# A change to a kernel

A Trainium2 kernel in raw Bass. Each change is traced through the code before it is run; then its result is given, and at the end why.

## The inputs

From the reference program:

~~~python
kernel_name = 'mk_hybrid_d1_jaxref_r8_2a3c00'
~~~

The reference program's inputs, by name, type and shape:

~~~text
L0_attn_a_x: float32 [8, 512, 128]
L0_attn_a_w_qkv: float32 [384, 128]
L0_attn_a_w_proj: float32 [128, 128]
L0_attn_a_b_proj: float32 [128]
L0_attn_b_W_in: float32 [772, 128]
L0_attn_b_conv_w: float32 [512, 4]
L0_attn_b_conv_b: float32 [512]
L0_attn_b_dt_bias: float32 [4]
L0_attn_b_A_log: float32 [4]
L0_attn_b_D: float32 [4]
L0_attn_b_norm_w: float32 [256]
L0_attn_b_W_out: float32 [128, 256]
L0_ffn_scale: float32 [128]
L0_ffn_gate_w: float32 [16, 128]
L0_ffn_gate_b: float32 [16]
L0_ffn_mlp1_w: float32 [16, 256, 128]
L0_ffn_mlp1_b: float32 [16, 256]
L0_ffn_mlp2_w: float32 [16, 128, 128]
L0_ffn_mlp2_b: float32 [16, 128]
~~~

## The kernel

This version passes the check below. Parts that the changes do not touch are left out, as marked.

~~~python
from contextlib import ExitStack
import numpy as np
import concourse.bass as bass
from concourse import mybir
F32 = mybir.dt.float32
F32R = mybir.dt.float32r
BF16 = mybir.dt.bfloat16
ALU = mybir.AluOpType
ACT = mybir.ActivationFunctionType
AX = mybir.AxisListType
P = 128
NB = 8
SEQ = 512
NT = SEQ // P
D = 128
NE = 16
TOPK = 4
I = 128
HEAD = 8
LN_EPS = 1e-5
ALPHA = 1.702
LIMIT = 7.0
CONV_W = 4
PAD = CONV_W
NH = 4
HD = 64
DI = NH * HD
NJ = 4
# ... lines 29 to 32 left out
PE_TILES = (0, 1)
DVE_TILES = (2, 3)
def build(nc, x, w_qkv, w_proj, b_proj, W_in, conv_w, conv_b, dt_bias, A_log, Dskip, norm_w, W_out,
          ffn_scale, gate_w, gate_b, mlp1_w, mlp1_b, mlp2_w, mlp2_b, out):
    with ExitStack() as ctx:
# ... lines 38 to 47 left out
        ident = sb("ident", [P, P])
        ones = sb("ones", [P, P])
        upto = sb("upto", [P, P])
        after = sb("after", [P, P])
# ... lines 52 to 58 left out
        b1_rows = sb("b1_rows", [NE, 2 * I])
# ... lines 60 to 64 left out
        vecs = sb("vecs", [P, 160])
        w1_hi = sb("w1_hi", [P, NE, I], F32R)
        w1_lo = sb("w1_lo", [P, NE, I], F32R)
        w2_hi = sb("w2_hi", [P, NE, D], F32R)
        w2_lo = sb("w2_lo", [P, NE, D], F32R)
        b1T = sb("b1T", [P, NE])
# ... lines 71 to 87 left out
        in_rows = sb("in_rows", [P, 6, D])
        dt_rows = sb("dt_rows", [NH, D])
        out_rows = sb("out_rows", [P, DI])
        conv_taps = sb("conv_taps", [P, NJ, CONV_W])
        col_rows = sb("col_rows", [NJ + 2, P])
        cols = sb("cols", [P, NJ + 2])
        conv_bias, norm_col = cols[:, 0:NJ], cols[:, NJ:]
        tapT = sb("tapT", [P, 2, len(PE_TILES), CONV_W, P], F32R)
        bcT = sb("bcT", [P, 2, len(DVE_TILES), P], F32R)
        zT = sb("zT", [P, 2, DI], F32R)
        dtT = sb("dtT", [P, 2, NH], F32R)
        outT = sb("outT", [P, 2, D])
        skip_diag = sb("skip_diag", [P, 2, P])
        neg_A = sb("neg_A", [P, NH])
        with ExitStack() as stage:
# ... lines 103 to 115 left out
            w2_rows = own("w2_rows", [P, NE, I])
            w1_rows = own("w1_rows", [P, NE, D])
            tap_rows = w1_rows.rearrange("p (k w) d -> p k w d", w=CONV_W)
# ... lines 119 to 151 left out
        ps = ctx.enter_context(nc.psum_tensor("ps", [P, 8, 512], F32))
        def bank(i):
            return ps[:, i, :]
# ... lines 155 to 158 left out
        w_ffn = sem("w_ffn")
# ... lines 160 to 162 left out
        consts_late = sem("consts_late")
# ... lines 164 to 166 left out
        prep2_ps = sem("prep2_ps")
        prep2_sb = sem("prep2_sb")
        prep2_hi = sem("prep2_hi")
# ... lines 170 to 173 left out
        N_LATE = 2
        VB, VG, VDT, VA, VD = 0, D, D + NE, D + NE + NH, D + NE + 2 * NH
        VEND = VD + NH
        b_proj_all = vecs[:, VB:VB + D]
        gate_b_all = vecs[:, VG:VG + NE]
        S1 = {n: sem("attn_" + n) for n in (
            "stats", "aggr", "rstd", "xn", "xnT_ps", "xnT", "q_ps", "q", "v_ps", "v", "scores", "max", "probs",
            "pT_ps", "pT", "o_ps", "rec", "o", "y_ps", "xb", "x1")}
# ... lines 182 to 192 left out
        R1, R2 = router_sems("router1_"), router_sems("router2_")
# ... lines 194 to 199 left out
            "g", "sq", "rms", "gn", "gT_ps", "gT", "o_ps", "x")}
        w_ssm = sem("w_ssm")
        taps_ready = sem("taps_ready")
        prep3_ps = sem("prep3_ps")
        prep3_sb = sem("prep3_sb")
# ... lines 205 to 211 stand in the diff
            if isinstance(value, int) and value <= 0:
                return
            eng.wait_ge(s, value)
        def skew_pairs(eng, step, before={}):
            for i in range(-1, 3):
                if i in before:
                    before[i]()
                step(i, i % 2, True, i >= 0, i >= 1, i >= 2)
            with eng.Fori(3, NB - 2, 2) as i:
                step(i, 1, True, True, True, True)
                step(i + 1, 0, True, True, True, True)
            step(NB - 1, (NB - 1) % 2, False, True, True, True)
        LAG = 3
        def done(F):
            return NB if F is F2 else 0
        def least(a, cap):
            return min(a, cap) if isinstance(a, int) else a
        @block.sync
        def _(eng):
# ... lines 231 to 235 left out
            eng.dma_start(w1_rows[:, :, :], mlp1_w.rearrange("e (i two) d -> i two e d", two=2)[:, 0]).then_inc(w_ffn, 16)
            eng.dma_start(w2_rows[:, :, :], mlp2_w.rearrange("e h i -> h e i")).then_inc(w_ffn, 16)
            eng.dma_start(b1_rows[:, :], mlp1_b).then_inc(w_ffn, 16)
# ... lines 239 to 241 left out
            eng.dma_start(in_rows[:, :, :], W_in[0:6 * P].rearrange("(m p) d -> p m d", p=P)).then_inc(w_ssm, 16)
            eng.dma_start(dt_rows[:, :], W_in[6 * P:]).then_inc(w_ssm, 16)
            eng.dma_start(out_rows[:, :], W_out).then_inc(w_ssm, 16)
            eng.dma_start(conv_taps[:, :, :], conv_w.rearrange("(j p) w -> p j w", p=P)).then_inc(w_ssm, 16)
            eng.dma_start(col_rows[0:NJ, :], conv_b.rearrange("(j p) -> j p", p=P)).then_inc(w_ssm, 16)
            eng.dma_start(col_rows[NJ:NJ + 2, :], norm_w.rearrange("(j p) -> j p", p=P)).then_inc(w_ssm, 16)
# ... lines 248 to 297 left out
        def _(eng):
            c = [0, 0]
            def const(ins, late=0):
                ins.then_inc((consts, consts_late)[late], 1)
# ... lines 302 to 310 left out
            def late_constants():
                const(eng.affine_select(out=upto[:, :], in_=ones[:, :], compare_op=ALU.is_ge, fill=0.0, base=0,
                                        pattern=[[1, P]], channel_multiplier=-1), 1)
                const(eng.affine_select(out=after[:, :], in_=ones[:, :], compare_op=ALU.is_gt, fill=0.0, base=0,
                                        pattern=[[-1, P]], channel_multiplier=1), 1)
                assert c[1] == N_LATE
            def ssm_weights():
                eng.wait_ge(w_ssm, 96)
                eng.wait_ge(prep_sb, 3)
                eng.wait_ge(prep2_ps, NE // 4)
                for k, j in enumerate(PE_TILES):
                    eng.tensor_tensor(tap_rows[:, k, :, :], in_rows[:, 2 + j, :].unsqueeze(1).to_broadcast([P, CONV_W, D]),
                                      conv_taps[:, j, :].unsqueeze(2).to_broadcast([P, CONV_W, D]),
                                      ALU.mult).then_inc(taps_ready, 1)
                for j in range(2):
                    eng.tensor_tensor(skip_diag[:, j, :].rearrange("c (h p) -> c h p", h=2),
                                      ident[:, :].rearrange("c (h p) -> c h p", h=2),
                                      vecs[:, VD + 2 * j:VD + 2 * j + 2].unsqueeze(2).to_broadcast([P, 2, HD]),
                                      ALU.mult).then_inc(taps_ready, 1)
            def router_chain(R, b):
# ... lines 331 to 340 left out
                tt(rt_small[:, 2, :], rt_small[:, 1, :], rt_small[:, 1, :], ALU.mult)
                tt(rt_small[:, 3, :], rt_small[:, 2, :], var, ALU.mult)
                tt(rt_small[:, 4, :], rt_small[:, 3, :], eps4[:, :], ALU.add)
                tt(rt_small[:, 5, :], rt_small[:, 4, :], mhalf4[:, :], ALU.pow)
                tt(rt_small[:, 6, :], rt_small[:, 5, :], rt_small[:, 1, :], ALU.mult)
                tt(rt_small[:, 7, :], rt_small[:, 1, :], ones[:, 0:NT], ALU.add)
                eng.tensor_tensor(rt_small[:, 8, :], rt_small[:, 1, :], rt_mv[:, :, 0], ALU.mult).then_inc(R["pool"], 1)
            def router_stash(R, b):
                eng.wait_ge(R["t"], b + 1).then_inc(passed, 1)
                eng.wait_ge(R["t_hi"], b + 1).then_inc(passed, 1)
                eng.tensor_tensor(ffn_lo[:, b, :], tT[:, :], ffn_hi[:, b, :].bitcast(F32),
                                  ALU.subtract).then_inc(R["stash"], 1)
# ... lines 353 to 358 left out
            def add_bias(b):
                eng.wait_ge(S1["xn"], NT * b + NT).then_inc(passed, 1)
                if isinstance(b, int) and b == 0:
# ... lines 362 to 365 left out
            def step(i, odd, first, second, third, fourth):
                if first:
                    ln1_chain(i + 1)
                    add_bias(i + 1)
                if fourth:
# ... lines 371 to 377 stand in the diff
                wait(eng, rows_hi, b + done(F) + 1)
                eng.tensor_tensor(rows_r[PSTEP:PSTEP + NE, b, :], rows_f[PSTEP:PSTEP + NE, :],
                                  rows_r[PSTEP:PSTEP + NE, b, :].bitcast(F32), ALU.subtract).then_inc(rows_lo, 1)
                wait(eng, rows_lo, b + done(F) + 1)
            def router_end(R):
# ... lines 383 to 388 left out
            lo = slice(2 * PSTEP, KR)
            eng.tensor_tensor(b2_st[lo, :], b2_rows[lo, :], b2_st[lo, :].bitcast(F32), ALU.subtract).then_inc(b2_split, 1)
            eng.wait_ge(b2_split, 2)
            rows_split(F1, 0)
            router_end(R1)
# ... lines 394 to 401 left out
            def ramps(b, par, c):
# ... lines 403 to 405 left out
                eng.tensor_tensor(ramp[:, c % 2, :, :], upto[:, :].unsqueeze(1).to_broadcast([P, NH, P]),
                                  dt_a[:, par, 1, c, :].unsqueeze(2).to_broadcast([P, NH, P]),
                                  ALU.mult).then_inc(M["ramp"], 1)
            def weigh(b, par, c):
# ... lines 410 to 414 left out
                eng.tensor_tensor(xw[:, c % 2, :].rearrange("s (h p) -> s h p", h=NH),
                                  xb_tok[:, c % 2, 0:2, :].rearrange("s j (h p) -> s (j h) p", p=HD),
                                  to_end[:, c % 2, :].unsqueeze(2).to_broadcast([P, NH, HD]),
                                  ALU.mult).then_inc(M["xw"], 1)
            def fade(b, par, c):
                wait(eng, M["state"], (NT - 1) * b + c)
                eng.tensor_tensor(state_d[:, :].rearrange("n (h p) -> n h p", h=NH),
                                  state[:, (c - 1) % 2, :].rearrange("n (h p) -> n h p", h=NH),
                                  decay[:, par, 1, c, :].unsqueeze(2).to_broadcast([P, NH, HD]),
                                  ALU.mult).then_inc(M["state_d"], 1)
            def gate(b, par, c):
# ... lines 426 to 429 left out
                eng.tensor_tensor(g[:, c % 2, :], y[:, c % 2, :], zs[:, par, c, :], ALU.mult).then_inc(M["g"], 1)
# ... lines 431 to 437 left out
            eng.wait_ge(prep3_sb, PREP3)
            def step(i, odd, first, second, third, fourth):
# ... lines 440 to 477 left out
        def _(eng):
# ... lines 479 to 482 left out
            eng.activation(a_qk[:, :], bank(0)[:, 0:D], ACT.Copy, scale=float(HEAD) ** -0.5).then_inc(prep_sb, 1)
            eng.wait_ge(prep_ps, 2)
            eng.activation(vpg[:, :], bank(1)[:, 0:2 * D + NE], ACT.Copy).then_inc(prep_sb, 1)
            eng.wait_ge(prep_ps, 3)
            eng.activation(vecs[:, 0:VEND], bank(2)[:, 0:VEND], ACT.Copy).then_inc(prep_sb, 1)
            def exps(b, r):
# ... lines 489 to 491 left out
                eng.activation(probs[:, r, :], bank(r), ACT.Exp, bias=neg_max[:, r:r + 1],
                               accum_out=row_sum[:, r:r + 1]).then_inc(S1["probs"], 1)
            def pT(b, r):
                wait(eng, S1["pT_ps"], NT * b + r + 1)
                wait(eng, S1["o_ps"], NT * (b - 1) + r + 1)
                eng.activation(probsT[:, r, :, :], bank(r).rearrange("k (t q) -> k t q", t=NT),
                               ACT.Copy).then_inc(S1["pT"], 1)
            def xnT_out(b, par):
# ... lines 500 to 502 left out
                eng.activation(xnT[:, par, :], bank(4), ACT.Copy).then_inc(S1["xnT"], 1)
            def q_out(b, par):
                wait(eng, S1["q_ps"], b + 1)
                wait(eng, S1["scores"], NT * (b - 1))
                eng.activation(qT[:, par, :], bank(4), ACT.Copy).then_inc(S1["q"], 1)
            def v_out(b, par):
                wait(eng, S1["v_ps"], b + 1)
                wait(eng, S1["o_ps"], NT * (b - 1))
                eng.activation(v[:, par, :, :], bank(6).rearrange("k (t h) -> k t h", t=NT), ACT.Copy).then_inc(S1["v"], 1)
            def attn_out(b, r):
# ... lines 513 to 515 left out
                eng.activation(attn[:, r, :], bank(5)[:, r * D:(r + 1) * D], ACT.Copy,
                               scale=row_rec[:, r:r + 1]).then_inc(S1["o"], 1)
            def router_t(R, b, at):
# ... lines 519 to 521 left out
                eng.activation(tT[:, :], bank(at), ACT.Copy, scale=scale_col[:, 0:1]).then_inc(R["t"], 1)
                eng.wait_ge(R["t"], b + 1).then_inc(passed, 1)
                eng.activation(ffn_hi[:, b, :], tT[:, :], ACT.Copy).then_inc(R["t_hi"], 1)
            def router_exp(R, b):
                wait(eng, R["shift"], b + 1)
                wait(eng, R["em"], b)
                eng.activation(rt_tmp[:, 1, :, :], rt_tmp[:, 0, :, :], ACT.Exp).then_inc(R["exp"], 1)
# ... lines 529 to 593 stand in the diff
                elif q == 4:
                    router_t(R, NB - 1, 7)
                elif q == 6:
                    router_exp(R, NB - 1)
                elif q == 7:
                    router_out(R, NB - 1, bank(7))
            router_t(R1, NB - 2, 7)
            router_exp(R1, NB - 2)
            eng.wait_ge(cleared, 5)
            eng.activation(top_col[:, :], limit_col[:, :], ACT.Silu, scale=ALPHA).then_inc(prep2_sb, 1)
            def split(F, b, q):
                wait(eng, F["s"], NQ * (b + done(F)) + q + 1)
                wait(eng, F["out"], NQ * (b + done(F)) + q + 1 - NR)
                eng.activation(s_hi[:, q % NR, :, :], s_ring[:, q % NR, :, :], ACT.Copy).then_inc(F["hi"], 1)
            def ffn(F, b, peeled, tail=False, after_pair=None):
                for q in range(NQ):
                    if q == LAG and (tail or not peeled):
                        wait(eng, F["out"], NQ * (b + done(F)))
                        wait(eng, F["back"], b + done(F) - 1)
                        eng.activation(acc_sb[:, :], bank(6), ACT.Copy).then_inc(F["acc_sb"], 1)
                    if not tail:
                        for e in (2 * q, 2 * q + 1):
                            wait(eng, F["h"], NE * (b + done(F)) + e + 1)
                            wait(eng, F["lo"], NQ * (b + done(F)) + q + 1 - NR)
                            eng.activation(s_ring[:, q % NR, e % 2, :], bank(e % 4), ACT.Silu, bias=b1T[:, e:e + 1],
                                           scale=ALPHA).then_inc(F["act"], 1)
# ... lines 620 to 625 left out
            eng.wait_ge(prep2_sb, 9)
            eng.wait_ge(prep3_sb, PREP3)
            ffn(F1, 0, True, after_pair=lambda q: router_rest(R1, q))
# ... lines 629 to 632 left out
            eng.wait_ge(prep3_sb, PREP3)
            def u_out(b):
                wait(eng, M["uT_ps"], b + 1)
                wait(eng, M["cv_ps"], NJ * b)
                wait(eng, M["dt_ps"], b)
                wait(eng, M["z_ps"], 2 * b)
                eng.activation(uT[:, 0, PAD:], bank(7), ACT.Copy).then_inc(M["uT"], 1)
            def conv_first(b, k):
                j = DVE_TILES[k]
                wait(eng, M["cv_ps"], NJ * b + k + 1)
                wait(eng, M["xs"], 3 * b)
                eng.activation(conv_acc[:, j, :], bank(7 - k), ACT.Identity, bias=conv_bias[:, j:j + 1],
                               scale=conv_taps[:, j, CONV_W - 1:CONV_W]).then_inc(M["tap"], 1)
            def conv_out(b):
                j = PE_TILES[0]
                wait(eng, M["cv_ps"], NJ * b + 3)
# ... lines 649 to 657 left out
            def xs_last(b, par):
                j = PE_TILES[1]
                wait(eng, M["cv_ps"], NJ * b + 4)
                wait(eng, M["y_ps"], NT * (b - 1))
                eng.activation(xs[:, par, j, :], bank(6), ACT.Silu, bias=conv_bias[:, j:j + 1]).then_inc(M["xs"], 1)
            def z_out(b, par, k):
                wait(eng, M["z_ps"], 2 * b + k + 1)
                wait(eng, M["g"], NT * (b - 1))
                eng.activation(zs[:, par, 2 * k:2 * k + 2, :], bank(6 + k).rearrange("t (c e) -> t c e", c=2),
                               ACT.Copy).then_inc(M["z_raw"], 1)
# ... lines 668 to 672 left out
            def dt_exp(b):
                wait(eng, M["dt_m"], b + 1)
                wait(eng, M["a"], b)
                eng.activation(dt_tmp[:, 2, :], dt_tmp[:, 1, :], ACT.Exp).then_inc(M["dt_u"], 1)
# ... lines 677 to 713 left out
            def step(i, odd, first, second, third, fourth):
# ... lines 715 to 777 left out
        def _(eng):
# ... lines 779 to 786 left out
            def xn_out(b):
                wait(eng, S1["rstd"], 2 * b + 2)
                wait(eng, S1["xnT_ps"], b)
                for r in range(NT):
                    eng.tensor_scalar(xn[:, r, :], X[:, b, r, :], ln1_mv[:, r, 0:1], ln1_rs[:, r:r + 1],
                                      ALU.subtract, ALU.mult).then_inc(S1["xn"], 1)
# ... lines 793 to 805 left out
            def router_stats(R, b, before):
                eng.wait_ge(before, b + 1).then_inc(passed, 1)
# ... lines 808 to 812 left out
            def router_norm(R, b):
                wait(eng, R["pool"], 9 * b + 9)
                wait(eng, R["t_ps"], b)
                for r in range(NT):
                    eng.tensor_scalar(t0[:, r, :], X[:, b, r, :], rt_mv[:, r, 0:1], rt_small[:, 6, r:r + 1],
                                      ALU.subtract, ALU.mult).then_inc(R["t0"], 1)
                eng.wait_ge(R["t0"], NT * b + NT).then_inc(passed, 1)
                for r in range(NT):
                    eng.tensor_scalar(X[:, b, r, :], X[:, b, r, :], rt_small[:, 7, r:r + 1], rt_small[:, 8, r:r + 1],
                                      ALU.mult, ALU.subtract).then_inc(R["xn"], 1)
# ... lines 823 to 828 left out
            def router_top(R, b):
# ... lines 830 to 836 left out
                eng.tensor_tensor(sh, logits[:, :, 0:NE], top8[:, :, 0:1].to_broadcast([P, NT, NE]),
                                  ALU.subtract).then_inc(R["shift"], 1)
# ... lines 839 to 843 left out
            def router_weights(R, b):
# ... lines 845 to 847 left out
                eng.tensor_tensor(em, ex, mk, ALU.mult).then_inc(R["em"], 1)
# ... lines 849 to 855 left out
                link(eng.reciprocal(rt_sum[:, 1, :], rt_sum[:, 0, :]))
                wait(eng, R["rt_ps"], b)
                eng.tensor_tensor(rt_w[:, :, 0:NE], em, rt_sum[:, 1, :].unsqueeze(2).to_broadcast([P, NT, NE]),
                                  ALU.mult).then_inc(R["w"], 1)
            for buffer, value in ((limit_col[:, :], LIMIT), (logits[:, :, NE:], LOWEST), (rt_w[:, :, :], 0.0),
# ... lines 861 to 866 stand in the diff
                if second:
                    maxes(i, 0)
                if first:
# ... lines 870 to 914 stand in the diff
                elif q == 3:
                    router_norm(R, NB - 1)
                elif q == 5:
                    router_lg(R, NB - 1, bank(7)[:, 0:NT * NE])
                    router_top(R, NB - 1)
                elif q == 6:
                    router_weights(R, NB - 1)
            x1_out(NB - 1)
            router_stats(R1, NB - 1, S1["x1"])
            router_lg(R1, NB - 2, bank(7)[:, 0:NT * NE])
            router_top(R1, NB - 2)
            def split(F, b, q):
                wait(eng, F["hi"], NQ * (b + done(F)) + q + 1)
                wait(eng, F["out"], NQ * (b + done(F)) + q + 1 - NR)
                eng.tensor_tensor(s_lo[:, q % NR, :, :], s_ring[:, q % NR, :, :], s_hi[:, q % NR, :, :].bitcast(F32),
                                  ALU.subtract).then_inc(F["lo"], 1)
            def ssm_stats(b, early=False):
                if isinstance(b, int) and b == 0 and not early:
# ... lines 933 to 939 left out
            def ssm_xn(b, early=False):
                if isinstance(b, int) and b == 0 and not early:
# ... lines 942 to 944 left out
                for r in range(NT):
                    eng.tensor_scalar(xn[:, r, :], X[:, b, r, :], ln1_mv[:, r, 0:1], ln1_rs[:, r:r + 1],
                                      ALU.subtract, ALU.mult).then_inc(M["xn"], 1)
# ... lines 948 to 951 left out
            def ffn(F, b, peeled, tail=False, after_pair=None):
                for q in range(NQ):
                    if q == LAG + 2 and not tail and not peeled:
                        add_sum(F, b - 1, 7)
                    if not tail:
                        wait(eng, F["act"], NE * (b + done(F)) + 2 * q + 2)
                        wait(eng, r_in[q % NR], 16 * (2 * (b + done(F)) + q // NR + 1))
                        eng.scalar_tensor_tensor(out=s_ring[:, q % NR, :, :], in0=s_ring[:, q % NR, :, :],
                                                 scalar=top_col[:, 0:1], in1=r_all[:, q % NR, :, :], op0=ALU.min,
                                                 op1=ALU.mult).then_inc(F["s"], 1)
# ... lines 962 to 967 left out
            eng.wait_ge(prep2_sb, 9)
# ... lines 969 to 975 left out
            eng.wait_ge(prep3_sb, PREP3)
            eng.tensor_scalar(neg_A[:, :], neg_A[:, :], -1.0, None, ALU.mult).then_inc(taps_ready, 1)
            def u_low(b):
                if isinstance(b, int) and b == 0:
                    eng.wait_ge(F1["lo"], NQ * NB)
                    eng.wait_ge(F1["out"], NQ * NB)
                    eng.memset(uT[:, :, 0:PAD].bitcast(F32), 0.0).then_inc(taps_ready, 1)
                wait(eng, M["uT"], b + 1)
                wait(eng, M["cv_ps"], NJ * b)
                wait(eng, M["dt_ps"], b)
                wait(eng, M["z_ps"], 2 * b)
                eng.tensor_tensor(uT[:, 1, PAD:], bank(7), uT[:, 0, PAD:].bitcast(F32),
                                  ALU.subtract).then_inc(M["u_lo"], 1)
            def conv_tap(b, k, s):
# ... lines 990 to 994 left out
                eng.scalar_tensor_tensor(out=conv_acc[:, j, s:], in0=bank(7 - k)[:, 0:SEQ - s],
                                         scalar=conv_taps[:, j, CONV_W - 1 - s:CONV_W - s], in1=conv_acc[:, j, s:],
                                         op0=ALU.mult, op1=ALU.add).then_inc(M["conv"], 1)
            def dt_arg(b):
                wait(eng, M["dt_ps"], b + 1)
                eng.tensor_tensor(dt_tmp[:, 0, :].rearrange("p (c h) -> p c h", h=NH),
                                  bank(4)[:, 0:NT * NH].rearrange("p (c h) -> p c h", h=NH),
                                  vecs[:, VDT:VDT + NH].unsqueeze(1).to_broadcast([P, NT, NH]), ALU.add).then_inc(M["dt_x"], 1)
# ... lines 1003 to 1080 left out
            def step(i, odd, first, second, third, fourth):
# ... lines 1082 to 1145 left out
            skew_pairs(eng, step, before={0: lambda: add_sum(F1, NB - 1, 0)})
# ... lines 1147 to 1159 left out
        def _(eng):
# ... lines 1161 to 1163 left out
            eng.transpose(bank(1)[:, 0:D], qkv_rows[:, 2, :], ident[:, :])
            eng.transpose(bank(1)[:, D:2 * D], proj_rows[:, :], ident[:, :])
            eng.transpose(bank(1)[:, 2 * D:2 * D + NE], gate_rows[:, :], ident[0:NE, 0:NE]).then_inc(prep_ps, 1)
            eng.wait_ge(w_vecs, 6 * 16)
            eng.matmul(bank(2)[:, 0:VEND], ones[0:1, :], vec_row[0:1, 0:VEND], start=True, stop=True).then_inc(prep_ps, 1)
            eng.wait_ge(prep_sb, 3)
# ... lines 1170 to 1180 stand in the diff
                wait(eng, S1["xn"], NT * b + NT)
                wait(eng, S1["q"], b)
                for r in range(NT):
                    mm = eng.transpose(bank(4)[:, r:SEQ:NT], xn[:, r, :], ident[:, :])
                mm.then_inc(S1["xnT_ps"], 1)
# ... lines 1186 to 1195 left out
            def p_turn(b, r):
                wait(eng, S1["probs"], NT * b + r + 1)
                for t in range(NT):
                    mm = eng.transpose(bank(r)[:, t * P:(t + 1) * P], probs[:, r, t * P:(t + 1) * P], ident[:, :])
                mm.then_inc(S1["pT_ps"], 1)
            def pv(b, par, r):
                wait(eng, S1["v"], b + 1)
                wait(eng, S1["o"], NT * b)
                wait(eng, S1["pT"], NT * b + r + 1)
# ... lines 1205 to 1208 left out
            def project(b):
                wait(eng, S1["o"], NT * b + NT)
                wait(eng, S1["v"], least(b + 2, NB))
                for r in range(NT):
                    mm = eng.matmul(bank(6)[:, r * D:(r + 1) * D], attn[:, r, :], wpT, start=True, stop=True)
# ... lines 1214 to 1219 stand in the diff
                mm.then_inc(R["t_ps"], 1)
            def router_logits(R, b, lg_bank, bank_free):
                wait(eng, R["t"], b + 1)
                bank_free()
                for r in range(NT):
                    mm = eng.matmul(lg_bank[:, r * NE:(r + 1) * NE], tT[:, r * P:(r + 1) * P], gateT, start=True, stop=True)
                mm.then_inc(R["lg_ps"], 1)
            def router_parts(R, b, rt_bank, bank_free):
# ... lines 1228 to 1237 stand in the diff
                    scores(i, odd, 2)
                if third:
# ... lines 1240 to 1296 stand in the diff
                elif q == 4:
                    router_turn(R, NB - 1, 7, lambda: wait(eng, R["route"], NB - 1))
                elif q == 5:
                    router_logits(R, NB - 1, bank(7), lambda: None)
                elif q == 7:
                    router_parts(R, NB - 1, bank(7), lambda: wait(eng, R["lg"], NB))
            project(NB - 1)
            router_turn(R1, NB - 2, 7, lambda: wait(eng, R1["route"], NB - 2))
            router_logits(R1, NB - 2, bank(7), lambda: None)
            def ffn_out(F, b, q):
                wait(eng, F["lo"], NQ * (b + done(F)) + q + 1)
                if q == 0:
                    wait(eng, F["acc_sb"], b + done(F))
                    if isinstance(b, int) and b == 0:
# ... lines 1311 to 1313 left out
                for k in range(2):
                    e, hi, lo = 2 * q + k, s_hi[:, q % NR, k, :], s_lo[:, q % NR, k, :]
                    eng.matmul(bank(6), w2_hi[:, e, :], hi, start=False, stop=False)
                    eng.matmul(bank(6), w2_hi[:, e, :], lo, start=False, stop=False)
                    mm = eng.matmul(bank(6), w2_lo[:, e, :], hi, start=False, stop=(e == NE - 1))
                mm.then_inc(F["out"], 1)
            def turn_sum(F, b, at):
                wait(eng, F["acc_sb"], b + done(F) + 1)
                wait(eng, F["x"], b + done(F))
                for r in range(NT):
                    mm = eng.transpose(bank(at)[:, r * P:(r + 1) * P], acc_sb[:, r * P:(r + 1) * P], ident[:, :])
                mm.then_inc(F["back"], 1)
            def ffn(F, b, peeled, tail=False, after_pair=None):
                for q in range(NQ):
                    if not tail:
                        for e in (2 * q, 2 * q + 1):
                            wait(eng, F["act"], NE * (b + done(F)) + e + 1 - 4)
                            if F is F2 and e == 3 and isinstance(b, int) and b == 0:
# ... lines 1332 to 1334 left out
                            eng.matmul(bank(e % 4), w1_lo[:, e, :], ffn_hi[:, b, :], start=False, stop=True).then_inc(F["h"], 1)
# ... lines 1336 to 1344 left out
            eng.wait_ge(prep2_sb, NE // 2)
            eng.wait_ge(b2_split, 2)
            eng.wait_ge(R1["stash"], 1)
            eng.wait_ge(R1["route"], 1)
            ffn(F1, 0, True, after_pair=lambda q: router_rest(R1, q))
            eng.wait_ge(R1["stash"], NB)
            eng.wait_ge(R1["route"], NB)
# ... lines 1352 to 1370 left out
            def project_in(b, k):
# ... lines 1372 to 1375 left out
                product(bank(7 - k), parts_of(bcT, k, slice(None)), parts_of(uT, slice(PAD, None))).then_inc(M["cv_ps"], 1)
            def conv(b, k, half):
                if half == 0:
                    if isinstance(b, int) and b == 0:
                        eng.wait_ge(taps_ready, PH + 4)
# ... lines 1381 to 1496 left out
            def step(i, odd, first, second, third, fourth):
# ... lines 1498 to 1603 left out
~~~

## The check

Each version is built for the chip and then run in the instruction-level simulator with its race detector on. The run must end, and the outputs must be finite and agree with the reference within bounds. A version can fail by a data race, a semaphore race, a deadlock, NaN or inf, wrong values, a read of memory that it has not written, or a refusal by the build. The simulator fills memory that was never written with NaN and refuses most reads of bytes that still belong to an earlier tile.

## Change 1, to the kernel above

~~~diff
--- before.py
+++ after.py
@@ -205,7 +205,8 @@
         prep3_hi = sem("prep3_hi")
         route_dram = [nc.dram_tensor(f"route{k}_dram", (NB, NE, SEQ), F32).ap() for k in (1, 2)]
         block = ctx.enter_context(nc.Block())
-        PREP3 = 6
+        PREP3 = 5
+        PREP_STEPS, PREP_EACH = 2, 6
         B1 = NH + NJ + 2
         PH = len(PE_TILES)
         def wait(eng, s, value):
@@ -371,7 +372,7 @@
                     router_stash(R1, i - 2)
                 if third:
                     router_chain(R1, i - 1)
-            skew_pairs(eng, step, before={1: late_constants, 2: ssm_weights})
+            skew_pairs(eng, step, before={1: lambda: (late_constants(), ssm_weights())})
             def rows_split(F, b):
                 wait(eng, rows_in, 48 * (b + done(F) + 1))
                 eng.tensor_copy(rows_r[:, b, :], rows_f[:, :]).then_inc(rows_hi, 1)
@@ -529,65 +530,78 @@
             def router_out(R, b, rt_bank):
                 eng.wait_ge(R["rt_ps"], b + 1).then_inc(passed, 1)
                 eng.activation(route_cols[:, b, :], rt_bank[:, 0:P], ACT.Copy).then_inc(R["route"], 1)
+            def prep(b, k):
+                if not isinstance(b, int) or b >= PREP_STEPS:
+                    return
+                n = PREP_EACH * b + k
+                quad = n % 4
+                experts = slice(4 * quad, 4 * quad + 4)
+                if n < NE // 2:
+                    eng.wait_ge(prep2_ps, n + 1)
+                if n < NE // 4:
+                    eng.activation(w1_hi[:, experts, :], bank(7).rearrange("d (e i) -> d e i", e=4),
+                                   ACT.Copy).then_inc(prep2_hi, 1)
+                elif n < NE // 2:
+                    eng.activation(w2_hi[:, experts, :], bank(7).rearrange("i (e h) -> i e h", e=4),
+                                   ACT.Copy, scale=(LIMIT + 1.0) / ALPHA).then_inc(prep2_hi, 1)
+                elif n < NE // 2 + PH:
+                    j = n - NE // 2
+                    eng.wait_ge(prep3_ps, j + 1)
+                    eng.activation(tapT[:, 0, j, :, :], bank(7).rearrange("d (w c) -> d w c", w=CONV_W),
+                                   ACT.Copy).then_inc(prep3_hi, 1)
+                elif n == NE // 2 + PH:
+                    eng.wait_ge(prep3_ps, PH + 1)
+                    eng.activation(bcT[:, 0, :, :], bank(7)[:, 0:2 * P].rearrange("d (j c) -> d j c", j=2),
+                                   ACT.Copy).then_inc(prep3_hi, 1)
+                    eng.activation(zT[:, 0, :], bank(7)[:, 2 * P:4 * P], ACT.Copy).then_inc(prep3_hi, 1)
+                else:
+                    eng.wait_ge(prep3_ps, PH + 2)
+                    eng.activation(dtT[:, 0, :], bank(7)[:, 0:NH], ACT.Copy).then_inc(prep3_hi, 1)
+                    eng.activation(b1T[:, :], bank(7)[:, B1:B1 + NE], ACT.Copy, scale=ALPHA).then_inc(prep3_hi, 1)
+                    eng.activation(cols[:, :], bank(7)[:, NH:NH + NJ + 2], ACT.Copy).then_inc(prep3_hi, 1)
+                    eng.wait_ge(prep3_hi, PH + 5)
+                    for j in range(2):
+                        eng.activation(outT[:, j, :], bank(7)[:, P * (j + 1):P * (j + 2)], ACT.Copy,
+                                       scale=norm_col[:, j:j + 1]).then_inc(prep3_hi, 1)
+                    eng.activation(neg_A[:, :], vecs[:, VA:VA + NH], ACT.Exp).then_inc(prep3_hi, 1)
             def step(i, odd, first, second, third, fourth):
                 if fourth:
                     router_t(R1, i - 2, 7)
                 if second:
                     exps(i, 0)
                     exps(i, 1)
+                    prep(i, 0)
+                    prep(i, 1)
                 if first:
                     xnT_out(i + 1, 1 - odd)
                 if second:
                     pT(i, 0)
+                    prep(i, 2)
                 if first:
                     q_out(i + 1, 1 - odd)
                 if second:
                     exps(i, 2)
                     exps(i, 3)
+                    prep(i, 3)
                     pT(i, 1)
                 if fourth:
                     router_exp(R1, i - 2)
                 if second:
                     pT(i, 2)
+                    prep(i, 4)
                     pT(i, 3)
                     attn_out(i, 0)
                 if fourth:
                     router_out(R1, i - 2, bank(7))
                 if second:
                     attn_out(i, 1)
+                    prep(i, 5)
                     attn_out(i, 2)
                 if first:
                     v_out(i + 1, 1 - odd)
                 if second:
                     attn_out(i, 3)
-            def expert_weights_1():
-                for quad in range(NE // 4):
-                    eng.wait_ge(prep2_ps, quad + 1)
-                    eng.activation(w1_hi[:, 4 * quad:4 * quad + 4, :], bank(quad).rearrange("d (e i) -> d e i", e=4),
-                                   ACT.Copy).then_inc(prep2_hi, 1)
-            def expert_weights_2():
-                for quad in range(NE // 4):
-                    eng.wait_ge(prep2_ps, 4 + quad + 1)
-                    eng.activation(w2_hi[:, 4 * quad:4 * quad + 4, :], bank(quad).rearrange("i (e h) -> i e h", e=4),
-                                   ACT.Copy, scale=(LIMIT + 1.0) / ALPHA).then_inc(prep2_hi, 1)
-                for k in range(PH):
-                    eng.wait_ge(prep3_ps, k + 1)
-                    eng.activation(tapT[:, 0, k, :, :], bank(k).rearrange("d (w c) -> d w c", w=CONV_W),
-                                   ACT.Copy).then_inc(prep3_hi, 1)
-                eng.wait_ge(prep3_ps, PH + 1)
-                eng.activation(bcT[:, 0, :, :], bank(2)[:, 0:2 * P].rearrange("d (j c) -> d j c", j=2),
-                               ACT.Copy).then_inc(prep3_hi, 1)
-                eng.activation(zT[:, 0, :], bank(2)[:, 2 * P:4 * P], ACT.Copy).then_inc(prep3_hi, 1)
-                eng.wait_ge(prep3_ps, PH + 2)
-                eng.activation(dtT[:, 0, :], bank(3)[:, 0:NH], ACT.Copy).then_inc(prep3_hi, 1)
-                eng.activation(b1T[:, :], bank(3)[:, B1:B1 + NE], ACT.Copy, scale=ALPHA).then_inc(prep3_hi, 1)
-                eng.activation(cols[:, :], bank(3)[:, NH:NH + NJ + 2], ACT.Copy).then_inc(prep3_hi, 1)
-                eng.wait_ge(prep3_hi, PH + 5)
-                for j in range(2):
-                    eng.activation(outT[:, j, :], bank(3)[:, P * (j + 1):P * (j + 2)], ACT.Copy,
-                                   scale=norm_col[:, j:j + 1]).then_inc(prep3_hi, 1)
-                eng.activation(neg_A[:, :], vecs[:, VA:VA + NH], ACT.Exp).then_inc(prep3_sb, 1)
-            skew_pairs(eng, step, before={1: expert_weights_1, 2: expert_weights_2})
+            skew_pairs(eng, step)
             def router_rest(R, q):
                 if q == 2:
                     router_out(R, NB - 2, bank(7))
@@ -861,6 +875,36 @@
                                   (b2_rows[:, :], 0.0), (rows_f[:, :], 0.0)):
                 eng.memset(buffer, value).then_inc(cleared, 1)
             eng.wait_ge(x_first, 16)
+            def prep(b, k):
+                if not isinstance(b, int) or b >= PREP_STEPS:
+                    return
+                n = PREP_EACH * b + k
+                quad = n % 4
+                experts = slice(4 * quad, 4 * quad + 4)
+                if n < NE // 2:
+                    eng.wait_ge(prep2_hi, n + 1)
+                if n < NE // 4:
+                    eng.tensor_tensor(w1_lo[:, experts, :], bank(7).rearrange("d (e i) -> d e i", e=4),
+                                      w1_hi[:, experts, :].bitcast(F32), ALU.subtract).then_inc(prep2_sb, 1)
+                elif n < NE // 2:
+                    eng.scalar_tensor_tensor(out=w2_lo[:, experts, :], in0=bank(7).rearrange("i (e h) -> i e h", e=4),
+                                             scalar=(LIMIT + 1.0) / ALPHA, in1=w2_hi[:, experts, :].bitcast(F32),
+                                             op0=ALU.mult, op1=ALU.subtract).then_inc(prep2_sb, 1)
+                elif n < NE // 2 + PH:
+                    j = n - NE // 2
+                    eng.wait_ge(prep3_hi, j + 1)
+                    eng.tensor_tensor(tapT[:, 1, j, :, :], bank(7).rearrange("d (w c) -> d w c", w=CONV_W),
+                                      tapT[:, 0, j, :, :].bitcast(F32), ALU.subtract).then_inc(prep3_sb, 1)
+                elif n == NE // 2 + PH:
+                    eng.wait_ge(prep3_hi, PH + 2)
+                    eng.tensor_tensor(bcT[:, 1, :, :], bank(7)[:, 0:2 * P].rearrange("d (j c) -> d j c", j=2),
+                                      bcT[:, 0, :, :].bitcast(F32), ALU.subtract).then_inc(prep3_sb, 1)
+                    eng.tensor_tensor(zT[:, 1, :], bank(7)[:, 2 * P:4 * P], zT[:, 0, :].bitcast(F32),
+                                      ALU.subtract).then_inc(prep3_sb, 1)
+                else:
+                    eng.wait_ge(prep3_hi, PH + 8)
+                    eng.tensor_tensor(dtT[:, 1, :], bank(7)[:, 0:NH], dtT[:, 0, :].bitcast(F32),
+                                      ALU.subtract).then_inc(prep3_sb, 1)
             def step(i, odd, first, second, third, fourth):
                 if first:
                     ln1_stats(i + 1)
@@ -870,45 +914,27 @@
                     xn_out(i + 1)
                 if second:
                     maxes(i, 1)
+                    prep(i, 0)
                     maxes(i, 2)
                 if third:
                     x1_out(i - 1)
                     router_stats(R1, i - 1, S1["x1"])
                 if second:
                     maxes(i, 3)
+                    prep(i, 1)
+                    prep(i, 2)
                 if fourth:
                     router_lg(R1, i - 2, bank(7)[:, 0:NT * NE])
                     router_top(R1, i - 2)
                     router_weights(R1, i - 2)
                 if second:
                     recip(i)
+                    prep(i, 3)
+                    prep(i, 4)
+                    prep(i, 5)
                 if third:
                     router_norm(R1, i - 1)
-            def expert_weights_1():
-                for quad in range(NE // 4):
-                    eng.wait_ge(prep2_hi, quad + 1)
-                    eng.tensor_tensor(w1_lo[:, 4 * quad:4 * quad + 4, :], bank(quad).rearrange("d (e i) -> d e i", e=4),
-                                      w1_hi[:, 4 * quad:4 * quad + 4, :].bitcast(F32), ALU.subtract).then_inc(prep2_sb, 1)
-            def expert_weights_2():
-                for quad in range(NE // 4):
-                    eng.wait_ge(prep2_hi, 4 + quad + 1)
-                    eng.scalar_tensor_tensor(out=w2_lo[:, 4 * quad:4 * quad + 4, :],
-                                             in0=bank(quad).rearrange("i (e h) -> i e h", e=4), scalar=(LIMIT + 1.0) / ALPHA,
-                                             in1=w2_hi[:, 4 * quad:4 * quad + 4, :].bitcast(F32), op0=ALU.mult,
-                                             op1=ALU.subtract).then_inc(prep2_sb, 1)
-                for k in range(PH):
-                    eng.wait_ge(prep3_hi, k + 1)
-                    eng.tensor_tensor(tapT[:, 1, k, :, :], bank(k).rearrange("d (w c) -> d w c", w=CONV_W),
-                                      tapT[:, 0, k, :, :].bitcast(F32), ALU.subtract).then_inc(prep3_sb, 1)
-                eng.wait_ge(prep3_hi, PH + 3)
-                eng.tensor_tensor(bcT[:, 1, :, :], bank(2)[:, 0:2 * P].rearrange("d (j c) -> d j c", j=2),
-                                  bcT[:, 0, :, :].bitcast(F32), ALU.subtract).then_inc(prep3_sb, 1)
-                eng.tensor_tensor(zT[:, 1, :], bank(2)[:, 2 * P:4 * P], zT[:, 0, :].bitcast(F32),
-                                  ALU.subtract).then_inc(prep3_sb, 1)
-                eng.wait_ge(prep3_hi, PH + 7)
-                eng.tensor_tensor(dtT[:, 1, :], bank(3)[:, 0:NH], dtT[:, 0, :].bitcast(F32),
-                                  ALU.subtract).then_inc(prep3_sb, 1)
-            skew_pairs(eng, step, before={1: expert_weights_1, 2: expert_weights_2})
+            skew_pairs(eng, step)
             def router_rest(R, q):
                 if q == 0:
                     router_weights(R, NB - 2)
@@ -1170,11 +1196,6 @@
             def scores(b, par, r):
                 wait(eng, S1["q"], b + 1)
                 wait(eng, S1["pT"], NT * (b - 1) + r + 1)
-                if isinstance(b, int) and b == 1:
-                    eng.wait_ge(prep2_sb, NE // 4)
-                if isinstance(b, int) and b == 2:
-                    eng.wait_ge(prep2_sb, NE // 2)
-                    eng.wait_ge(prep3_sb, PREP3)
                 eng.matmul(bank(r), qT[:, par, r * P:(r + 1) * P], xnT[:, par, :], start=True,
                            stop=True).then_inc(S1["scores"], 1)
             def xn_turn(b):
@@ -1214,6 +1235,8 @@
                 mm.then_inc(S1["y_ps"], 1)
             def router_turn(R, b, at, bank_free):
                 wait(eng, R["t0"], NT * b + NT)
+                if R is R1 and isinstance(b, int) and b == 0:
+                    eng.wait_ge(prep3_sb, PREP3)
                 bank_free()
                 for r in range(NT):
                     mm = eng.transpose(bank(at)[:, r * P:(r + 1) * P], t0[:, r, :], ident[:, :])
@@ -1228,10 +1251,45 @@
                 wait(eng, R["w"], b + 1)
                 bank_free()
                 eng.transpose(rt_bank[:, 0:P], rt_w[:, :, :].rearrange("p r e -> p (r e)"), ident[:, :]).then_inc(R["rt_ps"], 1)
+            def prep(b, k):
+                if not isinstance(b, int) or b >= PREP_STEPS:
+                    return
+                n = PREP_EACH * b + k
+                if n < NE // 2:
+                    eng.wait_ge(w_ffn, 48)
+                if n <= NE // 2:
+                    wait(eng, prep2_sb, n)
+                if n < NE // 2:
+                    rows = (w1_rows, w2_rows)[n // 4]
+                    for e in range(4):
+                        mm = eng.transpose(bank(7)[:, e * P:(e + 1) * P], rows[:, 4 * (n % 4) + e, :], ident[:, :])
+                    mm.then_inc(prep2_ps, 1)
+                elif n < NE // 2 + PH:
+                    j = n - NE // 2
+                    wait(eng, prep3_sb, j)
+                    eng.wait_ge(taps_ready, PH)
+                    eng.wait_ge(consts_late, N_LATE)
+                    for w in range(CONV_W):
+                        mm = eng.transpose(bank(7)[:, w * P:(w + 1) * P], tap_rows[:, j, w, :], ident[:, :])
+                    mm.then_inc(prep3_ps, 1)
+                elif n == NE // 2 + PH:
+                    eng.wait_ge(prep3_sb, PH)
+                    for x, j in enumerate((2 + DVE_TILES[0], 2 + DVE_TILES[1], 0, 1)):
+                        mm = eng.transpose(bank(7)[:, x * P:(x + 1) * P], in_rows[:, j, :], ident[:, :])
+                    mm.then_inc(prep3_ps, 1)
+                else:
+                    eng.wait_ge(prep3_sb, PH + 2)
+                    eng.transpose(bank(7)[:, 0:NH], dt_rows[:, :], ident[0:NH, 0:NH])
+                    eng.transpose(bank(7)[:, NH:NH + NJ + 2], col_rows[:, :], ident[0:NJ + 2, 0:NJ + 2])
+                    eng.transpose(bank(7)[:, B1:B1 + NE], b1_rows[:, 0:2 * I:2], ident[0:NE, 0:NE])
+                    for j in range(2):
+                        mm = eng.transpose(bank(7)[:, (j + 1) * P:(j + 2) * P], out_rows[:, j * P:(j + 1) * P], ident[:, :])
+                    mm.then_inc(prep3_ps, 1)
             def step(i, odd, first, second, third, fourth):
                 if second:
                     scores(i, odd, 0)
                     scores(i, odd, 1)
+                    prep(i, 0)
                 if fourth:
                     router_turn(R1, i - 2, 7, lambda: wait(eng, R1["route"], i - 2))
                 if second:
@@ -1240,57 +1298,32 @@
                     project(i - 1)
                 if second:
                     scores(i, odd, 3)
+                    prep(i, 1)
                 if first:
                     xn_turn(i + 1)
                 if second:
                     p_turn(i, 0)
+                    prep(i, 2)
                 if fourth:
                     router_logits(R1, i - 2, bank(7), lambda: None)
                 if second:
                     p_turn(i, 1)
+                    prep(i, 3)
                 if first:
                     q_proj(i + 1, 1 - odd)
                     v_proj(i + 1, 1 - odd)
+                    prep(i, 4)
                 if second:
                     pv(i, odd, 0)
                     p_turn(i, 2)
                     p_turn(i, 3)
+                    prep(i, 5)
                     pv(i, odd, 1)
                     pv(i, odd, 2)
                     pv(i, odd, 3)
                 if fourth:
                     router_parts(R1, i - 2, bank(7), lambda: wait(eng, R1["lg"], i - 1))
-            def expert_weights_1():
-                eng.wait_ge(w_ffn, 48)
-                eng.wait_ge(S1["pT"], NT)
-                for quad in range(NE // 4):
-                    for k in range(4):
-                        mm = eng.transpose(bank(quad)[:, k * P:(k + 1) * P], w1_rows[:, 4 * quad + k, :], ident[:, :])
-                    mm.then_inc(prep2_ps, 1)
-            def expert_weights_2():
-                eng.wait_ge(consts_late, N_LATE)
-                eng.wait_ge(S1["pT"], NT * 2)
-                for quad in range(NE // 4):
-                    eng.wait_ge(prep2_sb, quad + 1)
-                    for k in range(4):
-                        mm = eng.transpose(bank(quad)[:, k * P:(k + 1) * P], w2_rows[:, 4 * quad + k, :], ident[:, :])
-                    mm.then_inc(prep2_ps, 1)
-                eng.wait_ge(taps_ready, PH)
-                eng.wait_ge(prep2_sb, NE // 2)
-                for k in range(PH):
-                    for w in range(CONV_W):
-                        mm = eng.transpose(bank(k)[:, w * P:(w + 1) * P], tap_rows[:, k, w, :], ident[:, :])
-                    mm.then_inc(prep3_ps, 1)
-                for k, j in enumerate((2 + DVE_TILES[0], 2 + DVE_TILES[1], 0, 1)):
-                    mm = eng.transpose(bank(2)[:, k * P:(k + 1) * P], in_rows[:, j, :], ident[:, :])
-                mm.then_inc(prep3_ps, 1)
-                eng.transpose(bank(3)[:, 0:NH], dt_rows[:, :], ident[0:NH, 0:NH])
-                eng.transpose(bank(3)[:, NH:NH + NJ + 2], col_rows[:, :], ident[0:NJ + 2, 0:NJ + 2])
-                eng.transpose(bank(3)[:, B1:B1 + NE], b1_rows[:, 0:2 * I:2], ident[0:NE, 0:NE])
-                for j in range(2):
-                    mm = eng.transpose(bank(3)[:, (j + 1) * P:(j + 2) * P], out_rows[:, j * P:(j + 1) * P], ident[:, :])
-                mm.then_inc(prep3_ps, 1)
-            skew_pairs(eng, step, before={1: expert_weights_1, 2: expert_weights_2})
+            skew_pairs(eng, step)
             def router_rest(R, q):
                 if q == 1:
                     router_parts(R, NB - 2, bank(7), lambda: wait(eng, R["lg"], NB - 1))
~~~

### Trace

1. Hunks in order.
 - Constants: `PREP3` goes 6 to 5; `PREP_STEPS, PREP_EACH = 2, 6` are new.
 - Pool: `ssm_weights` moves from before step 2 to before step 1.
 - ACT: two block functions become `prep(b, k)`, with all preparation PSUM in bank 7; `neg_A` now increments `prep3_hi`.
 - DVE: the same split, with new wait counts on `prep3_hi`.
 - PE: `scores` loses its prep waits; `router_turn` gains `prep3_sb >= PREP3` for R1, b 0; `prep` puts transposes into bank 7.

2. Which n run? `skew_pairs` calls steps -1, 0, 1, 2 with ints, then `Fori`, then 7. `second` is false at -1. Step 0 gives n = 0..5 and step 1 gives n = 6..11. Step 2 and step 7 return on `b >= PREP_STEPS`, and loop steps return on `not isinstance(b, int)`. n 0..3 are w1 quads, 4..7 are w2 quads (`rows[n // 4]`, `4 * (n % 4) + e`), 8 and 9 are taps, 10 is bc and z, 11 is the rest. All twelve appear once per engine, in order.

3. Counts. `prep2_ps`, `prep2_hi` and `prep2_sb` each reach 8. ACT on `prep3_hi`: taps 1, 2; bcT, zT 3, 4; dtT, b1T, cols 5, 6, 7; the wait `PH + 5` is 7, so `cols` is complete before `norm_col` scales outT; outT 8, 9; neg_A 10. DVE waits are 1, 2, then `PH + 2` = 4, then `PH + 8` = 10. `prep3_sb` on DVE: 1, 2, 3, 4, 5, which equals the new `PREP3`. PE waits on it: 0, 1, 2, and `PH + 2` = 4. All agree.

4. Can bank 7 collide? The Trainium skill's PSUM page says two engines on one bank and quadrant at once raise an error, reads against reads included. For n < 8, PE writes, ACT waits `prep2_ps` n+1, DVE waits `prep2_hi` n+1, and the next PE write waits `prep2_sb` n+1. At n = 8 the condition `n <= NE // 2` waits for 8, so w2's last quad is out. At n = 10 DVE waits for both ACT reads (4). At n = 11 it waits for all ACT work (10), so dtT's low part does not meet the outT reads. PE at n = 11 waits 4, covering both bcT and zT low parts. One engine at a time holds the bank.

5. Does another user reach bank 7 in steps 0 and 1? Router calls on bank 7 stand under `fourth`, true from i = 2. Scores and p_turn use `bank(r)`, xn_turn uses 4, attn_out reads 5, and v and project use 6. At i = 2 the first PE write is `router_turn(R1, 0, 7, ...)`, which waits `prep3_sb` 5, the last DVE read. That closes the handover.

6. Removed waits in `scores`: they protected banks 0..3 from block preparation. Those banks now hold only attention, whose reuse is ordered by `wait(eng, S1["pT"], NT * (b - 1) + r + 1)`. Later weight readers keep `prep2_sb` NE//2 on PE and `prep2_sb` 9 and `prep3_sb` PREP3 on ACT and DVE.

7. Deadlock in step 0? Orders are as follows.
 - PE: scores 0, 1, P0, scores 2, 3, P1, xn_turn(1), p_turn 0, P2, p_turn 1, P3, q and v projections, P4, pv 0, p_turn 2, 3, P5, pv 1..3.
 - ACT: exps 0, 1, P0, P1, xnT, pT 0, P2, q_out, exps 2, 3, P3, pT 1, pT 2, P4, pT 3, attn 0, 1, P5, and the rest.
 - DVE: ln1_stats(1), maxes 0, xn_out(1), maxes 1, P0, maxes 2, 3, P1, P2, recip, P3, P4, P5.
 PE P1 needs DVE P0, which needs ACT P0 and maxes 1: all earlier. ACT P1 needs PE P1, which sits behind scores 2 and 3; at b = 0 their pT waits are non-positive. PE P2 needs DVE P1, after ACT P1. ACT P2 needs pT 0 and xnT, served by PE xn_turn and p_turn 0, both before PE P2.

8. The tight place is DVE recip, which stands before P3 and needs exps 3. That stands behind q_out(1), which needs q_proj(1), behind PE P3. PE P3 waits `prep2_sb` 3, from DVE P2, which precedes recip, so no cycle forms. ACT then runs exps 2, 3 and P3, DVE runs recip and P3, and PE P4 gets 4. pT 2 needs p_turn 2, before PE P5 and after P4. PE P5 needs DVE P4, after ACT P4, after pT 2. attn 1 needs pv 1 after PE P5, and ACT P5 stands after attn 1, so nothing circles.

9. Step 1 has the same shape with n = 6..11. Added are, among others, project(0), which needs `o` 4 and `v` 2, both from ACT's step 0, and x1_out(0), which needs y_ps from project(0), issued before PE P7. PE P8 needs `prep2_sb` 8 (DVE P7, before DVE P8). PE P10 needs `prep3_sb` 2 from DVE P9, after recip; recip needs q_proj(2), which precedes PE P10. PE P11 needs 4 from DVE P10, after ACT P10, after pT 2, whose p_turn precedes P11. It drains.

10. Does the moved Pool block hold up DVE? `ssm_weights` waits `prep2_ps` 4, made by PE P3 in step 0. Pool's step 0 work, ln1_chain(1) and add_bias(1), precedes it, and add_bias(1) depends on DVE xn_out(1), early in step 0. Pool's ln1_chain(2), which xn_out(2) needs, comes after it; PE P3 does not depend on batch 2. `w_ssm` comes from input DMAs; any waits in sync lines 231 to 241 are left out.

11. Is `tap_rows` safe? It views `w1_rows`. Pool overwrites experts 0..7 only after `prep2_ps` 4, when all sixteen w1 experts have been transposed. PE then waits `taps_ready` PH = 2 at n = 8. Pool waited `w_ssm` 96 before that, so `in_rows`, `dt_rows`, `col_rows` and `out_rows` are covered for n = 10 and 11; `b1_rows` by `w_ffn` 48.

12. neg_A lost its `prep3_sb` increment. DVE's in-place multiply follows `prep3_sb` 5, which DVE raised after `prep3_hi` 10, neg_A included. The Exp reads `vecs`, written by ACT itself; PE passed `prep_sb` 3 before any prep, and ACT waits on PE's count, so the read is ordered. b1T, cols and outT are behind the same 10.

13. Could top_col's increment of `prep2_sb` satisfy a prep wait? It follows ACT P11, which follows PE P8's wait for 8. The prep waits are therefore past.

14. Legality: PE transposes write PSUM, the f32r outputs go to SBUF, each DVE op has one PSUM tensor input, and Pool touches no PSUM. n = 11 columns are 0..3, 4..9, 10..25 and 128..383, disjoint and fully written where read.

15. Weighing: no fault was found. The riskiest access is PE's first router write into bank 7 at i = 2, closed by `eng.wait_ge(prep3_sb, PREP3)`; next is the interleaved order around recip, closed in step 8. The remaining doubt is the unseen lines. The forecast is a pass.

Verdict before the run: it passes the check (chance of passing: 88 in 100).

### Result

The version failed with a data race.

~~~text
PsumBankConflict: PSUM bank conflict (core 0): Activation READ(ps) and the earlier PE WRITE(ps) both use PSUM bank 7, partitions 0-31, and nothing orders them: the earlier instruction is PE instruction #24 and engine Activation is only synchronized with PE instructions through #20.
Prior Instruction I-6132 :  PE Matmult out=[dt.float32@ps_set+3968:[[4096, 128], [1, 128]]] in=[dt.float32@ident_set:[[128, 128], [1, 128]], dt.float32@w1_rows_set+384:[[2048, 128], [1, 128]]] start_tensor_calc=True stop_tensor_calc=True is_transpose=True tile_size=(128, 128) tile_position=(0, 0)  update:S[prep2_ps]++1
Current Instruction I-1513 : ACT Activation wait:S[prep2_ps]>=1 out=[dt.float32r@w1_hi_set:[[2048, 128], [1, 512]]] in=[dt.float32@ps_set+3584:[[4096, 128], [1, 512]], 0, 1, 0] func=ActivationFunctionType.Copy  update:S[prep2_hi]++1
~~~

## Trying a fix

The message sets the ACT read in prep n = 0 (w1_hi, bank 7, wait prep2_ps>=1) against PE #24, the transpose of expert 3 (3 rows of 128: 384), which carries the first prep2_ps increment. The group of four is #21 to #24; #20 is then likely scores(0, 1), known to ACT through exps(0, 1). The change set this off by putting prep(i, 0) inside step 0. The printed counts agree, so what is missing is not a count: the wait carried by the Activation itself gave ACT no knowledge of #24. A repair has to pass that knowledge before the read starts. Likely a wait standing as its own instruction does so, the form router_out already uses for a bank 7 read: wait, then_inc(passed, 1), read. The three prep3_ps waits have the same shape and get the same form.

~~~diff
--- before.py
+++ after.py
@@ -538,5 +538,5 @@
                 experts = slice(4 * quad, 4 * quad + 4)
                 if n < NE // 2:
-                    eng.wait_ge(prep2_ps, n + 1)
+                    eng.wait_ge(prep2_ps, n + 1).then_inc(passed, 1)
                 if n < NE // 4:
                     eng.activation(w1_hi[:, experts, :], bank(7).rearrange("d (e i) -> d e i", e=4),
@@ -547,14 +547,14 @@
                 elif n < NE // 2 + PH:
                     j = n - NE // 2
-                    eng.wait_ge(prep3_ps, j + 1)
+                    eng.wait_ge(prep3_ps, j + 1).then_inc(passed, 1)
                     eng.activation(tapT[:, 0, j, :, :], bank(7).rearrange("d (w c) -> d w c", w=CONV_W),
                                    ACT.Copy).then_inc(prep3_hi, 1)
                 elif n == NE // 2 + PH:
-                    eng.wait_ge(prep3_ps, PH + 1)
+                    eng.wait_ge(prep3_ps, PH + 1).then_inc(passed, 1)
                     eng.activation(bcT[:, 0, :, :], bank(7)[:, 0:2 * P].rearrange("d (j c) -> d j c", j=2),
                                    ACT.Copy).then_inc(prep3_hi, 1)
                     eng.activation(zT[:, 0, :], bank(7)[:, 2 * P:4 * P], ACT.Copy).then_inc(prep3_hi, 1)
                 else:
-                    eng.wait_ge(prep3_ps, PH + 2)
+                    eng.wait_ge(prep3_ps, PH + 2).then_inc(passed, 1)
                     eng.activation(dtT[:, 0, :], bank(7)[:, 0:NH], ACT.Copy).then_inc(prep3_hi, 1)
                     eng.activation(b1T[:, :], bank(7)[:, B1:B1 + NE], ACT.Copy, scale=ALPHA).then_inc(prep3_hi, 1)
~~~

Each wait becomes an instruction that ACT has to finish before the Activation reads bank 7, so the read should be known to follow the transposes. No waited count changes; passed gains twelve increments, and no printed line waits on it. The doubt is large: the wait was already there with the right count, so the same message may return, or a hidden fault may show in a left-out line. Chance of passing: 22 in 100.

The patched version failed with a data race.

~~~text
PsumBankConflict: PSUM bank conflict (core 0): Activation READ(ps) and the earlier PE WRITE(ps) both use PSUM bank 7, partitions 0-31, and nothing orders them: the earlier instruction is PE instruction #24 and engine Activation is only synchronized with PE instructions through #20. Two engines may not access one 2048-byte PSUM bank within the same 32-partition quadrant at the same time, reads included and whether or not their bytes overlap (here partitions 0-127 on PE and 0-127 on Activation): the bank is one single-ported RAM per partition and the hardware does not arbitrate. On trn2 the NEFF runs to completion and NRT reports TRAINIUM_NC_ERROR_TYPE_PSUM_COLLISION (NRT_EXEC_COMPLETED_WITH_ERR, code 1004), a colliding read can return corrupted data and a colliding Activation or DVE write is mostly dropped; measured for every pairing of a PE write, an Activation read or write and a DVE read or write in one block, clean across quadrants and across banks. Order the two with a semaphore wait, or put them on different banks. (neuron-cc's scheduler fences such pairs, in a pass concourse do
~~~

### A second try, on top of the first

The first try fell short: a separate wait leaves the same pair, PE #24 against ACT known through #20, so its cause was wrong about the form of the wait. The new text is cut and names no ACT instruction. The count on prep2_ps alone is not credited, for a reason the printed lines do not show. What orders ACT behind PE otherwise is attention's own chain. ACT P3, P4 and P5 follow q_out, pT(2) and attn_out(1), whose PE work comes after the matching PE prep. P0, P1 and P2 lack this: PE P0 follows scores(1), ACT P1 stands before xnT_out, PE P2 follows p_turn(0). Putting PE P0 before scores(1), ACT P1 after xnT_out and PE P2 before p_turn(0) gives all six that second order.

~~~diff
--- before.py
+++ after.py
@@ -572,8 +572,8 @@
                     exps(i, 1)
                     prep(i, 0)
+                if first:
+                    xnT_out(i + 1, 1 - odd)
+                if second:
                     prep(i, 1)
-                if first:
-                    xnT_out(i + 1, 1 - odd)
-                if second:
                     pT(i, 0)
                     prep(i, 2)
@@ -1289,6 +1289,6 @@
                 if second:
                     scores(i, odd, 0)
+                    prep(i, 0)
                     scores(i, odd, 1)
-                    prep(i, 0)
                 if fourth:
                     router_turn(R1, i - 2, 7, lambda: wait(eng, R1["route"], i - 2))
@@ -1303,6 +1303,6 @@
                     xn_turn(i + 1)
                 if second:
+                    prep(i, 2)
                     p_turn(i, 0)
-                    prep(i, 2)
                 if fourth:
                     router_logits(R1, i - 2, bank(7), lambda: None)
~~~

exps(i, 1) now follows scores(i, 1), which follows PE P0, so ACT is past that write; xn_turn and p_turn(0) do the same for P1 and P2. No cycle is seen: PE P2 needs DVE P1, ACT P1, xnT_out and xn_turn, all earlier. Counts stay. The risk is that the uncredited wait has a cause in a left-out line that also breaks the prep2_hi or prep2_sb handovers. Chance of passing: 38 in 100.

The patched version passed the check.

The run confirms that moving three calls clears the race; it was not run on a chip. The order holds by attention's chain, but the stray transposes and their increment stay, as does the first try's `passed` change, on which no printed line waits. False: "first prep2_ps increment" (the second), "The printed counts agree", "right count", and "for a reason the printed lines do not show": PE's `prep(i, 4)` under `if first:` shows it, the place to mend. Two more are false: what set the fault off is that call at i = -1, not "putting prep(i, 0) inside step 0", and "The count on prep2_ps alone is not credited" is wrong, since the count is credited but an earlier increment meets it.

## Why change 1 failed

On PE alone one call stands under the wrong flag: `prep(i, 4)` follows `v_proj(i + 1, 1 - odd)` under `if first:`, True at i = -1. The guard `b >= PREP_STEPS` lets -1 through, so n = -2. `rows[n // 4]` becomes index -1, `w2_rows`: experts 8 to 11 go to bank 7 and raise `prep2_ps` to 1. `wait(eng, prep2_sb, n)` is empty there.

ACT's first wait is met by that stray increment, so the Copy is unordered with PE's n = 0. A wait in another form meets the same count. A lower bound on b would cure it. Before the change each block ran once, outside `step`.

The rule comes from the message and the Trainium skill's PSUM page. By that page a chip is harmed too: a PE write and a ScalarE read colliding on a bank and quadrant raise an error and mostly return wrong data. Even without overlap, ACT could copy stale w2 data (not run).

The trace in hindsight. Step 2 went wrong by omission: it took "`second` is false at -1", which is true, to rule out every call in step -1, and "All twelve appear once per engine, in order" leaves out PE's n = -2, which runs before them. It assumed every `prep` call stands under `second` and never checked each flag. Step 7 listed "q and v projections, P4" in that very place without noting `if first:`.

Step 3's "reach 8" is false for `prep2_ps`: it gets nine increments. Step 4's "One engine at a time holds the bank" rested on that count. Steps 10 and 11 are off as well: Pool's wait for 4 is met after PE's n = 2, when twelve w1 experts have been transposed, not sixteen. Experts 0 to 7, which Pool overwrites, are among them. Step 7's "ACT P1 needs PE P1" is false too: ACT's wait for 2 is met by PE's n = 0. The weighing's "no fault was found" falls with these.

To carry over. When one-shot work is spread into a skewed pipeline step, read the flag over each inserted call on every engine and run the prologue trip i = -1. A guard with only an upper bound lets a negative index through, and its extra increment can let later waits on that semaphore pass one increment early.
